# A change to a kernel

A Trainium2 kernel in Tile for eight cores. Each change is traced through the code before it is run; then its result is given, and at the end why.

## The reference

~~~python
import numpy as np
import jax
import jax.numpy as jnp
def _softmax(x, axis=-1):
    return jax.nn.softmax(x, axis=axis)
def _gelu(x):
    return jax.nn.gelu(x, approximate=True)
def _silu(x):
    return jax.nn.silu(x)
def _sigmoid(x):
    return jax.nn.sigmoid(x)
def _layernorm(x, axis=-1, eps=1e-05):
    m = jnp.mean(x, axis=axis, keepdims=True)
    v = jnp.var(x, axis=axis, keepdims=True)
    return (x - m) / jnp.sqrt(v + eps)
def _scatter_add(tgt, idx, src, axis=0):
    return tgt.at[idx].add(src)
def _segment_sum(src, seg, n):
    return jax.ops.segment_sum(src, seg, n)
kernel_name = 'mk_prb_d1_jaxref_r8_713634'
def setup_float32(seed: int=0):
    np.random.seed(seed)
    _w = jnp.asarray
    def _L0_attn_setup():
        import math
        import jax, jax.numpy as jnp
        import numpy as np
        D_MODEL = 128
        N_HEADS = 16
        HEAD_DIM = D_MODEL // N_HEADS
        def build_rope_cache(seq_len, head_dim):
            half = head_dim // 2
            inv_freq = 1.0 / 10000.0 ** (jnp.arange(half, dtype=jnp.float32) / half)
            pos = jnp.arange(seq_len, dtype=jnp.float32)
            angles = jnp.outer(pos, inv_freq)
            return (jnp.cos(angles)[None, None], jnp.sin(angles)[None, None])
        def apply_rope(x, cos, sin):
            half = x.shape[-1] // 2
            x1, x2 = (x[..., :half], x[..., half:])
            return jnp.concatenate((x1 * cos - x2 * sin, x1 * sin + x2 * cos), axis=-1)
        key = jax.random.key(0)
        ks = jax.random.split(key, 5)
        B, S = (2, 256)
        bound = 1.0 / math.sqrt(D_MODEL)
        x = jax.random.normal(ks[0], (B, S, D_MODEL), dtype=jnp.float32)
        qkv_w = jax.random.uniform(ks[1], (3 * D_MODEL, D_MODEL), minval=-bound, maxval=bound, dtype=jnp.float32)
        qkv_b = jax.random.uniform(ks[2], (3 * D_MODEL,), minval=-bound, maxval=bound, dtype=jnp.float32)
        out_w = jax.random.uniform(ks[3], (D_MODEL, D_MODEL), minval=-bound, maxval=bound, dtype=jnp.float32)
        out_b = jax.random.uniform(ks[4], (D_MODEL,), minval=-bound, maxval=bound, dtype=jnp.float32)
        return {'x': x, 'qkv_w': qkv_w, 'qkv_b': qkv_b, 'out_w': out_w, 'out_b': out_b}
    _L0_attn_in = _L0_attn_setup()
    def _L0_ffn_setup():
        import jax, jax.numpy as jnp
        import numpy as np
        TOP_K = 2
        key = jax.random.key(0)
        ks = jax.random.split(key, 6)
        B, S, D, F, E = (2, 256, 128, 512, 8)
        sd = 1.0 / np.sqrt(D)
        sf = 1.0 / np.sqrt(F)
        return {'x': jax.random.normal(ks[0], (B, S, D), jnp.float32), 'gate_w': jax.random.normal(ks[1], (D, E), jnp.float32) * sd, 'w1': jax.random.normal(ks[2], (E, D, F), jnp.float32) * sd, 'b1': jax.random.normal(ks[3], (E, F), jnp.float32) * 0.01, 'w2': jax.random.normal(ks[4], (E, F, D), jnp.float32) * sf, 'b2': jax.random.normal(ks[5], (E, D), jnp.float32) * 0.01}
    _L0_ffn_in = _L0_ffn_setup()
    _d = {'L0_attn_x': _L0_attn_in['x'], 'L0_attn_qkv_w': _L0_attn_in['qkv_w'], 'L0_attn_qkv_b': _L0_attn_in['qkv_b'], 'L0_attn_out_w': _L0_attn_in['out_w'], 'L0_attn_out_b': _L0_attn_in['out_b'], 'L0_ffn_gate_w': _L0_ffn_in['gate_w'], 'L0_ffn_w1': _L0_ffn_in['w1'], 'L0_ffn_b1': _L0_ffn_in['b1'], 'L0_ffn_w2': _L0_ffn_in['w2'], 'L0_ffn_b2': _L0_ffn_in['b2']}
    _x0 = _d['L0_attn_x']
    _d['L0_attn_x'] = jax.random.normal(jax.random.fold_in(jax.random.key(0), 1), (8, 512, 128), dtype=_x0.dtype)
    del _x0
    return _d
def reference_float32(L0_attn_x, L0_attn_qkv_w, L0_attn_qkv_b, L0_attn_out_w, L0_attn_out_b, L0_ffn_gate_w, L0_ffn_w1, L0_ffn_b1, L0_ffn_w2, L0_ffn_b2):
    def _L0_attn_ref(x, qkv_w, qkv_b, out_w, out_b):
        import math
        import jax, jax.numpy as jnp
        import numpy as np
        D_MODEL = 128
        N_HEADS = 16
        HEAD_DIM = D_MODEL // N_HEADS
        def build_rope_cache(seq_len, head_dim):
            half = head_dim // 2
            inv_freq = 1.0 / 10000.0 ** (jnp.arange(half, dtype=jnp.float32) / half)
            pos = jnp.arange(seq_len, dtype=jnp.float32)
            angles = jnp.outer(pos, inv_freq)
            return (jnp.cos(angles)[None, None], jnp.sin(angles)[None, None])
        def apply_rope(x, cos, sin):
            half = x.shape[-1] // 2
            x1, x2 = (x[..., :half], x[..., half:])
            return jnp.concatenate((x1 * cos - x2 * sin, x1 * sin + x2 * cos), axis=-1)
        B, S, D = x.shape
        H, Hd = (N_HEADS, HEAD_DIM)
        qkv = x @ qkv_w.T + qkv_b
        qkv = qkv.reshape(B, S, 3, H, Hd).transpose(2, 0, 3, 1, 4)
        q, k, v = (qkv[0], qkv[1], qkv[2])
        cos, sin = build_rope_cache(S, Hd)
        q = apply_rope(q, cos, sin)
        k = apply_rope(k, cos, sin)
        scores = jnp.einsum('bhqd,bhkd->bhqk', q, k) / math.sqrt(Hd)
        causal = jnp.triu(jnp.ones((S, S), dtype=bool), k=1)
        scores = jnp.where(causal, jnp.finfo(scores.dtype).min, scores)
        attn = jax.nn.softmax(scores, axis=-1)
        out = jnp.einsum('bhqk,bhkd->bhqd', attn, v)
        out = out.transpose(0, 2, 1, 3).reshape(B, S, D)
        return out @ out_w.T + out_b
    def _L0_ffn_ref(x, gate_w, w1, b1, w2, b2):
        import jax, jax.numpy as jnp
        import numpy as np
        TOP_K = 2
        B, S, D = x.shape
        T = B * S
        xf = x.reshape(T, D)
        gate_scores = jax.nn.softmax(xf @ gate_w, axis=-1)
        topk_scores, topk_idx = jax.lax.top_k(gate_scores, TOP_K)
        topk_scores = topk_scores / jnp.sum(topk_scores, axis=-1, keepdims=True)
        h = jax.nn.gelu(jnp.einsum('td,edf->etf', xf, w1) + b1[:, None, :], approximate=False)
        y = jnp.einsum('etf,efd->etd', h, w2) + b2[:, None, :]
        tok = jnp.arange(T)
        y_sel = y[topk_idx.T, tok[None, :]]
        out = jnp.einsum('kt,ktd->td', topk_scores.T, y_sel)
        return out.reshape(B, S, D)
    x = L0_attn_x
    xn = _layernorm(x, axis=-1)
    x = x + _L0_attn_ref(xn, L0_attn_qkv_w, L0_attn_qkv_b, L0_attn_out_w, L0_attn_out_b) + _L0_ffn_ref(xn, L0_ffn_gate_w, L0_ffn_w1, L0_ffn_b1, L0_ffn_w2, L0_ffn_b2)
    return x
_drawn_inputs = setup_float32
def setup_float32(seed=0):
    import zlib
    import numpy as np
    out = dict(_drawn_inputs(seed))
    spreads = {}
    factors = {'L0_ffn_b1': 8.0, 'L0_ffn_b2': 8.0}
    for name, (base, spread) in spreads.items():
        noise = np.random.default_rng([zlib.crc32(name.encode()), seed]).standard_normal(out[name].shape)
        drawn = base * np.exp(spread * noise) if base else spread * noise
        out[name] = jnp.asarray(drawn.astype(out[name].dtype))
    for name, factor in factors.items():
        out[name] = (out[name] * factor).astype(out[name].dtype)
    return out
def setup_inputs():
    return {k: jnp.asarray(v).astype(jnp.bfloat16) for k, v in setup_float32(0).items()}
def reference(**inputs):
    out = reference_float32(**{k: v.astype(jnp.float32) for k, v in inputs.items()})
    return jax.tree.map(lambda v: v.astype(jnp.bfloat16), out)
~~~

## The kernel

This version passes the check below.

~~~python
import numpy as np
import ml_dtypes
from contextlib import ExitStack
from concourse import bass, mybir
from concourse.libnrt import PhysicalAddress, logical_to_physical_core_id
from concourse.replica_groups import get_dma_mask_from_physical
BF = mybir.dt.bfloat16
F32 = mybir.dt.float32
U32 = mybir.dt.uint32
ACT = mybir.ActivationFunctionType
ALU = mybir.AluOpType
ENG = mybir.EngineType
S, D, H, HD = 512, 128, 16, 8
E, F = 8, 512
NT = S // 128
CAP = 56
SAFE = 64.0
BIG = 3.0e38
A_ID, A_CS, A_END = 0, 256, 768
B_TRI, B_HM, B_I8, B_IS, B_CS, B_END = 0, 128, 640, 648, 1160, 1672
def input_shard_spec():
    return {"L0_attn_x": (("core_a", "core_b", "hbm"), None, None)}
def _tables():
    half = HD // 2
    inv = (1.0 / 10000.0 ** (np.arange(half, dtype=np.float32) / half)).astype(np.float32)
    ang = np.outer(np.arange(S, dtype=np.float32), inv)
    cs = np.zeros((128, 2, S), np.float32)
    for p in range(128):
        cs[p, 0] = np.cos(ang[:, p % 4])
        cs[p, 1] = np.sin(ang[:, p % 4]) * (-1.0 if p % 8 < 4 else 1.0)
    a = np.zeros((128, A_END), np.float32)
    a[:, 0:128] = np.eye(128)
    for p in range(128):
        a[p ^ 4, 128 + p] = 1.0
    a[:, A_CS:] = cs[:, :, 0:256].reshape(128, 512)
    b = np.zeros((128, B_END), np.float32)
    k = np.arange(128)[:, None]
    q = np.arange(128)[None, :]
    b[:, B_TRI : B_TRI + 128] = k <= q
    for p in range(128):
        j = (p % 32) // 8
        b[p, B_HM + j * 128 : B_HM + (j + 1) * 128] = 1.0
    b[:, B_I8 : B_I8 + 8] = np.arange(8)
    s = np.arange(1, 65)
    b[:, B_IS : B_IS + 512] = np.repeat(np.where(s <= CAP, s, -1), 8)
    b[:, B_CS:] = cs[:, :, 256:512].reshape(128, 512)
    return a.astype(ml_dtypes.bfloat16), b.astype(ml_dtypes.bfloat16)
def _head_blocks():
    p = np.arange(128)
    return (p[:, None] // HD == p[None, :] // HD).astype(ml_dtypes.bfloat16)
def _phys(logical, node):
    return PhysicalAddress.from_phys(logical_to_physical_core_id(logical, node), node_id=node)
def _to_rank0(arm):
    dst = _phys(arm.logical - arm.logical % 8, arm.node_id_4)
    return dict(
        pid=dst.pnc,
        routing_id=dst.rid,
        dma_engine_mask=get_dma_mask_from_physical(arm.pa.phys, dst.phys),
    )
def kernel(tc, ins, outs):
    nc = tc.nc
    x_d = ins["L0_attn_x"]
    qkvw_d, qkvb_d = ins["L0_attn_qkv_w"], ins["L0_attn_qkv_b"]
    ow_d, ob_d = ins["L0_attn_out_w"], ins["L0_attn_out_b"]
    gw_d = ins["L0_ffn_gate_w"]
    w1_d, b1_d, w2_d, b2_d = ins["L0_ffn_w1"], ins["L0_ffn_b1"], ins["L0_ffn_w2"], ins["L0_ffn_b2"]
    out = outs[0]
    a_np, b_np = _tables()
    a_d = nc.inline_tensor(a_np, name="ctab_a")
    b_d = nc.inline_tensor(b_np, name="ctab_b")
    blk_d = nc.inline_tensor(_head_blocks(), name="cblk")
    z_d = nc.inline_tensor(np.zeros((1, E * F), ml_dtypes.bfloat16), name="czero")
    with ExitStack() as es:
        P = es.enter_context(tc.sbuf_pool(name="per", bufs=1))
        W = es.enter_context(tc.sbuf_pool(name="work", bufs=3))
        PS = es.enter_context(tc.psum_pool(name="ps", bufs=1))
        PM = es.enter_context(tc.psum_pool(name="pm", bufs=1))
        turn = {"n": 0, "other": 1}
        def pair_of(n):
            return n % 3 if n < 7 else (n + 1) % 3
        def psS(shape=(128, 2, 512), dt=F32, pair=None):
            if pair is None:
                pair = pair_of(turn["n"])
                turn["n"] += 1
            return PS.tile(list(shape), dt, name=f"psS{pair}", tag=f"psS{pair}")
        def psX(shape=(128, 2, 512), dt=F32):
            turn["other"] = 3 - turn["other"]
            return psS(shape, dt, pair_of(turn["n"] + turn["other"]))
        bank = {"last": 0, "held": None}
        def psM(shape, dt=F32, hold=False, same=False):
            b = 1 - (bank["last"] if bank["held"] is None else bank["held"])
            b = bank["last"] if same else b
            bank["last"] = b
            if hold:
                bank["held"] = b
            return PM.tile(shape, dt, name=f"psM{b}", tag=f"psM{b}")
        mm = nc.tensor.matmul
        V = nc.vector
        PO = nc.gpsimd
        x_sb = P.tile([128, NT, D], BF, name="x_sb")
        xr = x_d[0, :, :].rearrange("(c p) d -> p c d", p=128)
        ta = P.tile([128, A_END], BF, name="ta")
        tb = P.tile([128, B_END], BF, name="tb")
        wq_sb = P.tile([128, 2, D], BF, name="wq_sb")
        wvo_sb = P.tile([128, 2, D], BF, name="wvo_sb")
        gw_sb = P.tile([128, E], BF, name="gw_sb")
        w1_sb = P.tile([128, E, F], BF, name="w1_sb")
        w2_sb = P.tile([128, E, 4, D], BF, name="w2_sb")
        bq = P.tile([128, D], BF, name="bq")
        wl = P.tile([128, E, F], BF, name="wl")
        w1m = P.tile([128, E, F], BF, name="w1m")
        b2b = P.tile([128, 4, D], BF, name="b2b")
        b2r = P.tile([128, D], BF, name="b2r")
        ob = P.tile([128, D], BF, name="ob")
        xo = P.tile([128, 3, D], F32, name="xo")
        x3 = P.tile([64, 2, D], BF, name="x3")
        xo3 = P.tile([64, 2, D], F32, name="xo3")
        warm = P.tile([128, 512], BF, name="warm")
        blk = P.tile([128, 128], BF, name="blk")
        es.enter_context(tc.manual_schedule(engines={ENG.PE, ENG.Activation, ENG.DVE, ENG.SP, ENG.Pool}))
        nc.scalar.preload_act_table_set("natural_log_exp_and_others")
        V.memset(bq[:], 0.0)
        V.memset(warm[:], 0.0)
        nc.sync.dma_start(out=x_sb[:, 0:2, :], in_=xr[:, 0:2, :])
        nc.scalar.dma_start(out=ta[:], in_=a_d[:])
        nc.sync.dma_start(out=wq_sb[:], in_=qkvw_d[0:256, :].rearrange("(t p) d -> p t d", p=128))
        PO.dma_start(out=x_sb[:, 2:4, :], in_=xr[:, 2:4, :])
        nc.sync.dma_start(out=bq[0:6:2, :], in_=qkvb_d[:].rearrange("(t d) -> t d", t=3))
        bsrc = qkvb_d[:].rearrange("(t h f i) -> t h f i", t=3, f=2, i=4)
        bdst = bq[1:5:2, :].rearrange("p (h f i) -> p h f i", f=2, i=4)
        nc.scalar.dma_start(out=bdst[:, :, 0, :], in_=bsrc[0:2, :, 1, :])
        nc.scalar.dma_start(out=bdst[:, :, 1, :], in_=bsrc[0:2, :, 0, :])
        PO.dma_start(out=gw_sb[:], in_=gw_d[:, :])
        nc.sync.dma_start(out=tb[:], in_=b_d[:])
        nc.sync.dma_start(out=wvo_sb[:, 0, :], in_=qkvw_d[256:384, :])
        nc.sync.dma_start(out=wvo_sb[:, 1, :], in_=ow_d[:, :])
        eps = P.tile([128, 1], F32, name="eps")
        V.memset(eps[:], 1e-5)
        V.memset(b2r[:], 0.0)
        ones_mat = P.tile([128, 128], BF, name="ones_mat")
        V.memset(ones_mat[:], 1.0)
        vp = P.tile([128, NT, H, 9], BF, name="vp")
        PO.memset(vp[:], 1.0)
        PO.dma_start(out=blk[:], in_=blk_d[:])
        PO.dma_start(out=ob[:], in_=ob_d[:].unsqueeze(0).broadcast_to([128, D]))
        PO.dma_start(out=b2r[0:8, :], in_=b2_d[:, :])
        gatep = P.tile([128, NT, 8], BF, name="gatep")
        PO.dma_start(out=x3[:], in_=x_d[0, 384:512, :].rearrange("(p j) d -> p j d", j=2))
        nc.sync.dma_start(out=w1_sb[0:127, :, :], in_=w1_d[:, 0:127, :].rearrange("e d f -> d e f"))
        nc.sync.dma_start(out=w1_sb[127:128, :, :], in_=b1_d[:, :].unsqueeze(0))
        nc.sync.dma_start(out=wl[127:128, :, :].rearrange("p e f -> p (e f)"), in_=z_d[:])
        nc.sync.dma_start(out=wl[0:127, :, :], in_=w1_d[:, 127, :].unsqueeze(0).broadcast_to([127, E, F]))
        for p in range(2):
            nc.sync.dma_start(
                out=b2b[p * 64 : p * 64 + 64, :, :],
                in_=b2_d[:, :].rearrange("(e p) d -> p e d", p=2)[p : p + 1].broadcast_to([64, 4, D]),
            )
        nc.sync.dma_start(out=w2_sb[:], in_=w2_d[:, :, :].rearrange("e (c f) d -> f e c d", f=128))
        ident = ta[:, 0:128]
        idperm = ta[:, 0:256]
        csA = ta[:, A_CS:A_END].rearrange("p (s n) -> p s n", s=2)
        csB = tb[:, B_CS:B_END].rearrange("p (s n) -> p s n", s=2)
        tri = tb[:, B_TRI : B_TRI + 128]
        hmask = tb[:, B_HM : B_HM + 512].rearrange("p (j n) -> p j n", j=4)
        iota8 = tb[:, B_I8 : B_I8 + 8]
        iotas = tb[:, B_IS : B_IS + 512].rearrange("p (s e) -> p s e", e=8)
        pwarm = psM([128, 512])
        for _ in range(6):
            mm(pwarm[:], lhsT=warm[:, 0:128], rhs=warm[:], start=True, stop=True)
        st6 = P.tile([128, NT, 6], F32, name="st6")
        mv = P.tile([128, NT, 2], F32, name="mv")
        lnv = P.tile([128, NT], F32, name="lnv")
        rstd = P.tile([128, NT], F32, name="rstd")
        xn = P.tile([128, NT, D], BF, name="xn")
        xnT = P.tile([128, S], BF, name="xnT")
        xT = P.tile([128, S], BF, name="xT")
        wqk = P.tile([128, 2, 2, 128], BF, name="wqk")
        wvo = P.tile([128, 2, 128], BF, name="wvo")
        wvT, woT = wvo[:, 0, :], wvo[:, 1, :]
        def stats(c0):
            for c in (c0, c0 + 1):
                V.bn_stats(st6[:, c, :], x_sb[:, c, :])
            for c in (c0, c0 + 1):
                V.bn_aggr(mv[:, c, :], st6[:, c, :])
        def rst(c0):
            nc.scalar.activation(lnv[:, c0 : c0 + 2], mv[:, c0 : c0 + 2, 1], ACT.Ln, bias=eps[:])
            nc.scalar.activation(rstd[:, c0 : c0 + 2], lnv[:, c0 : c0 + 2], ACT.Exp, scale=-0.5)
        def norm(c0):
            for c in (c0, c0 + 1):
                V.tensor_scalar(
                    xn[:, c, :], x_sb[:, c, :], mv[:, c, 0:1], rstd[:, c : c + 1], op0=ALU.subtract, op1=ALU.mult
                )
        def trans(c0, src, dst, copy):
            px = psM([128, 2, 128], BF)
            for c in range(2):
                nc.tensor.transpose(px[:, c, :], src[:, c0 + c, :], ident)
            copy(dst[:, c0 * 128 : c0 * 128 + 256], px[:].rearrange("p c t -> p (c t)"))
        rot = P.tile([128, 2, S], BF, name="rot")
        qm = P.tile([128, 4, S], BF, name="qm")
        kT = rot[:, 1, :]
        def qk_bias(ts, pq4=None):
            if pq4 is None:
                pq4 = psS()[:].rearrange("p t (s n) -> p t s n", s=2)
            for t in ts:
                mm(
                    pq4[:, t, :, :],
                    lhsT=bq[:],
                    rhs=ident[:, 2 * t : 2 * t + 2].unsqueeze(2).broadcast_to([128, 2, 256]),
                    start=True,
                    stop=False,
                    skip_group_check=True,
                )
            return pq4
        def qk(c0, pq4):
            n0 = c0 * 128
            for t in range(2):
                for s in range(2):
                    mm(
                        pq4[:, t, s, :],
                        lhsT=wqk[:, t, s, :],
                        rhs=xnT[:, n0 : n0 + 256],
                        start=False,
                        stop=(s == 1),
                        skip_group_check=True,
                    )
            return pq4
        def rope_mul(c0, pq4, lo, n):
            c = csA if c0 == 0 else csB
            tt = W.tile([128, 2, 2, n], BF, name="tt")
            V.tensor_tensor(
                tt[:],
                pq4[:, :, :, lo : lo + n],
                c[:, :, lo : lo + n].unsqueeze(1).broadcast_to([128, 2, 2, n]),
                op=ALU.mult,
            )
            return tt
        def rope_add(c0, tt, lo, n, mid=lambda: None, eng=V):
            o = c0 * 128 + lo
            eng.tensor_tensor(rot[:, :, o : o + n], tt[:, :, 0, :], tt[:, :, 1, :], op=ALU.add)
            mid()
            eng.tensor_tensor(
                qm[:, :, o : o + n],
                rot[:, 0, o : o + n].unsqueeze(1).broadcast_to([128, 4, n]),
                hmask,
                op=ALU.mult,
            )
        def rope(c0, pq4, lo, n):
            rope_add(c0, rope_mul(c0, pq4, lo, n), lo, n)
        def vproj(c0, same=False):
            pv = psM([128, 4, 128], same=same)
            for c in range(2):
                n0 = (c0 + c) * 128
                mm(pv[:, c, :], lhsT=xnT[:, n0 : n0 + 128], rhs=wvT, start=True, stop=False)
                mm(pv[:, c, :], lhsT=ident[:, 4:5].broadcast_to([128, 128]), rhs=bq[:], start=False, stop=True)
            return pv
        def vcopy(c0, pv):
            V.tensor_copy(vp[:, c0 : c0 + 2, :, 0:8], pv[:, 0:2, :].rearrange("p c (h d) -> p c h d", d=8))
        scale = 1.0 / float(np.sqrt(HD))
        aT = P.tile([128, NT, 128], BF, name="aT")
        po_of = {}
        pend = []
        def keep_warm(o, first):
            mm(o, lhsT=warm[:, 0:128], rhs=warm[:, 0 : o.shape[-1]], start=first, stop=first, skip_group_check=True)
        def busy(n, cols=512):
            ps = psS()
            for _ in range(n):
                keep_warm(ps[:, 0, 0:cols], True)
            return ps
        def score_mm(qb, kb, gp, ps=None):
            ps = ps or psS()
            for gi in range(2):
                g = gp * 2 + gi
                mm(
                    ps[:, gi, :].rearrange("p (j q) -> p j q", j=4),
                    lhsT=kT[32 * g : 32 * g + 32, kb * 128 : (kb + 1) * 128],
                    rhs=qm[32 * g : 32 * g + 32, :, qb * 128 : (qb + 1) * 128],
                    start=True,
                    stop=True,
                )
            return ps
        def expo(qb, kb, gp, ps):
            pT = W.tile([128, 8, 128], BF, name="pT", bufs=8)
            nc.scalar.activation(pT[:], ps[:].rearrange("p g (j q) -> p (g j) q", j=4), ACT.Exp, scale=scale)
            if kb == qb:
                PO.affine_select(
                    pT[:],
                    pT[:],
                    pattern=[[0, 8], [1, 128]],
                    base=0,
                    channel_multiplier=-1,
                    compare_op=ALU.is_ge,
                    fill=0.0,
                )
            pend.append((qb, kb, gp, pT))
        def score(qb, kb, gp, ps=None):
            expo(qb, kb, gp, score_mm(qb, kb, gp, ps))
        def score2(qb, kb):
            pss = [score_mm(qb, kb, gp) for gp in range(2)]
            for gp in range(2):
                expo(qb, kb, gp, pss[gp])
        def open_po(qb, dummies=0):
            pb = psM([128, 512], hold=True)
            po_of[qb] = [pb[:, 0 : H * 9].rearrange("p (h d) -> p h d", d=9), 0, pb]
            for _ in range(dummies):
                keep_warm(pb[:], True)
        def av(n=1, dummies=0):
            for _ in range(n):
                qb, kb, gp, pT = pend.pop(0)
                if qb not in po_of:
                    open_po(qb)
                po, done, pb = po_of[qb]
                total = (qb + 1) * 2
                for hh in range(8):
                    mm(
                        po[:, gp * 8 + hh, :],
                        lhsT=pT[:, hh, :],
                        rhs=vp[:, kb, gp * 8 + hh, :],
                        start=(done == 0 and hh == 0),
                        stop=(done == total - 1 and hh == 7),
                        skip_group_check=True,
                    )
                po_of[qb][1] += 1
                for _ in range(dummies):
                    keep_warm(pb[:, 144:512], False)
        def finish(qb, mid=lambda: None):
            po = po_of[qb][0]
            bank["held"] = None
            rec = W.tile([128, H], F32, name="rec")
            V.reciprocal(rec[:], po[:, :, 8])
            mid()
            at = W.tile([128, H, 8], BF, name="at")
            V.tensor_tensor(at[:], po[:, :, 0:8], rec[:].unsqueeze(2).broadcast_to([128, H, 8]), op=ALU.mult)
            return at
        def finish_t(qb, at):
            pat = psM([128, 128], BF)
            nc.tensor.transpose(pat[:], at[:].rearrange("p h d -> p (h d)"), ident)
            V.tensor_copy(aT[:, qb, :], pat[:])
        gm = P.tile([128, 2, 128], BF, name="gm")
        chk = P.tile([1, 2], F32, name="chk")
        flag = P.tile([1, 2], mybir.dt.int32, name="flag")
        limit = SAFE / ((D + 1) * scale)
        def gram(pg):
            for t in range(2):
                mm(pg[:, t, :], lhsT=wqk[:, t, 0, :], rhs=wqk[:, t, 0, :], start=True, stop=False)
                mm(pg[:, t, :], lhsT=bq[:], rhs=bq[:], start=False, stop=True)
        def check_scores_mm(pc):
            for t in range(2):
                mm(
                    pc[:, t * H : (t + 1) * H],
                    lhsT=gm[:, t, :],
                    rhs=blk[:].rearrange("p (h d) -> p h d", d=HD)[:, :, 0],
                    start=True,
                    stop=True,
                    skip_group_check=True,
                )
        def check_cells(pc):
            V.tensor_reduce(chk[:, 0:1], pc, axis=mybir.AxisListType.X, op=ALU.max)
            yield
            V.tensor_scalar(flag[:, 0:1], chk[:, 0:1], CAP + 0.5, None, op0=ALU.is_gt)
        stats(0)
        rst(0)
        pw = psS()
        trans(0, x_sb, xT, nc.scalar.copy)
        for t in range(2):
            mm(pw[:, 0, t * 256 : (t + 1) * 256], lhsT=wq_sb[:, t, :], rhs=idperm, start=True, stop=True)
        norm(0)
        nc.scalar.copy(wqk[:].rearrange("p t s d -> p (t s d)"), pw[:, 0, :])
        pqA = qk_bias((0,))
        trans(0, xn, xnT, V.tensor_copy)
        qk_bias((1,), pqA)
        stats(2)
        qk(0, pqA)
        rst(2)
        rope(0, pqA, 0, 128)
        for t in range(2):
            mm(pw[:, 1, t * 128 : (t + 1) * 128], lhsT=wvo_sb[:, t, :], rhs=ident, start=True, stop=True)
        gram(pw[:, 1, 256:512].rearrange("p (t n) -> p t n", t=2))
        nc.scalar.copy(wvo[:].rearrange("p t d -> p (t d)"), pw[:, 1, 0:256])
        nc.scalar.activation(gm[:].rearrange("p t n -> p (t n)"), pw[:, 1, 256:512], ACT.Abs)
        trans(2, x_sb, xT, nc.scalar.copy)
        psg = psM([128, 512])
        psg8 = psg[:, 0 : (NT + 1) * 8].rearrange("p (c e) -> p c e", e=8)
        keep_warm(psg[:, 64:512], True)
        score2(0, 0)
        norm(2)
        ropeA = rope_mul(0, pqA, 128, 128)
        trans(2, xn, xnT, V.tensor_copy)
        for c in range(NT):
            mm(psg8[:, c, :], lhsT=xT[:, c * 128 : (c + 1) * 128], rhs=gw_sb[:], start=True, stop=True)
        mm(psg8[:, NT, :], lhsT=ones_mat[:], rhs=gw_sb[:], start=True, stop=True)
        lg = P.tile([128, NT, 8], F32, name="lg")
        sgw = P.tile([128, 8], F32, name="sgw")
        rope_add(0, ropeA, 128, 128, lambda: V.tensor_copy(sgw[:], psg8[:, NT, :]))
        pqB = qk_bias((0, 1))
        pvA = vproj(0, same=True)
        score2(1, 1)
        qk(2, pqB)
        V.tensor_tensor(
            lg[:],
            sgw[:].unsqueeze(1).broadcast_to([128, NT, 8]),
            mv[:, :, 0:1].broadcast_to([128, NT, 8]),
            op=ALU.mult,
        )
        vcopy(0, pvA)
        V.tensor_tensor(lg[:], psg8[:, 0:NT, :], lg[:], op=ALU.subtract)
        m8 = P.tile([128, NT, 8], F32, name="m8")
        i8 = P.tile([128, NT, 8], U32, name="i8")
        for c in range(NT):
            V.max(m8[:, c, :], lg[:, c, :])
        for c in range(NT):
            V.max_index(i8[:, c, :], m8[:, c, :], lg[:, c, :])
        ropeB0 = rope_mul(2, pqB, 0, 128)
        ropeB1 = rope_mul(2, pqB, 128, 128)
        PO.memset(xn[:, :, 127:128], 1.0)
        dd = P.tile([128, NT], F32, name="dd")
        idf = P.tile([128, NT, 2], F32, name="idf")
        eq = P.tile([128, NT, 2, 8], F32, name="eq")
        sel = P.tile([128, 2 * NT, 8], BF, name="sel")
        ed = P.tile([128, NT], F32, name="ed")
        gw12 = P.tile([128, NT, 2], F32, name="gw12")
        pos = P.tile([128, NT, 8], BF, name="pos")
        G = P.tile([128, NT, 64, 8], BF, name="G")
        Gw = P.tile([128, NT, 8, 64], BF, name="Gw")
        xgT = P.tile([128, E, NT, CAP], BF, name="xgT")
        def fold(e, eng=V):
            eng.tensor_tensor(w1m[:, e, :], w1_sb[:, e, :], wl[:, e, :], op=ALU.subtract)
        pvB = vproj(2)
        check_scores_mm(pvB[:, 2, 0:32])
        score(1, 0, 0)
        def diffs():
            V.tensor_tensor(dd[:], m8[:, :, 1], m8[:, :, 0], op=ALU.subtract)
            V.tensor_copy(idf[:], i8[:, :, 0:2])
            V.tensor_scalar(
                sel[:, NT:, :].rearrange("p c e -> p (c e)"), pvB[:, 2, 0:32], limit, 64.0, op0=ALU.is_gt, op1=ALU.mult
            )
        rope_add(2, ropeB0, 0, 128, diffs)
        open_po(0, 1)
        score(1, 0, 1, busy(1, 256))
        av(2)
        def picks():
            V.tensor_tensor(dd[:], dd[:], rstd[:], op=ALU.mult)
            V.tensor_tensor(
                eq[:],
                iota8.unsqueeze(1).unsqueeze(1).broadcast_to([128, NT, 2, 8]),
                idf[:].unsqueeze(3).broadcast_to([128, NT, 2, 8]),
                op=ALU.is_equal,
            )
        rope_add(2, ropeB1, 128, 128, eng=PO)
        score(2, 2, 0, busy(1, 256))
        picks()
        V.tensor_tensor(sel[:, 0:NT, :], eq[:, :, 0, :], eq[:, :, 1, :], op=ALU.add)
        vcopy(2, pvB)
        nc.scalar.activation(ed[:], dd[:], ACT.Exp)
        ps221 = busy(1)
        pp = psM([128, 128])
        mm(pp[:, 0:32], lhsT=tri, rhs=sel[:, 0:NT, :].rearrange("p c e -> p (c e)"), start=True, stop=True)
        mm(pp[0:1, 32:96], lhsT=ones_mat[:, 0:1], rhs=sel[:].rearrange("p c e -> p (c e)"), start=True, stop=True)
        score(2, 2, 1, ps221)
        at0 = finish(0)
        V.tensor_tensor(
            pos[:].rearrange("p c e -> p (c e)"),
            pp[:, 0:32],
            sel[:, 0:NT, :].rearrange("p c e -> p (c e)"),
            op=ALU.mult,
        )
        def onehot(c):
            V.tensor_tensor(
                G[:, c, :, :], iotas, pos[:, c, :].unsqueeze(1).broadcast_to([128, 64, 8]), op=ALU.is_equal
            )
        def weigh(eng, c):
            eng.tensor_tensor(
                Gw[:, c, :, :],
                G[:, c, :, :].rearrange("p s e -> p e s"),
                gatep[:, c, :].unsqueeze(2).broadcast_to([128, 8, 64]),
                op=ALU.mult,
            )
        pxg_of = {}
        def gather_mm(c):
            pxg = pxg_of[c] = psM([128, 64 * 8])
            mm(
                pxg[:, 0 : CAP * 8],
                lhsT=xn[:, c, :],
                rhs=G[:, c, 0:CAP, :].rearrange("p s e -> p (s e)"),
                start=True,
                stop=True,
            )
        def gather_copy(c):
            V.tensor_copy(
                xgT[:, :, c, :].rearrange("p e s -> p s e"),
                pxg_of[c][:, 0 : CAP * 8].rearrange("p (s e) -> p s e", e=8),
            )
        GT = P.tile([128, NT, 4, 128], BF, name="GT")
        ysb = P.tile([128, 4, NT, D], BF, name="ysb")
        hT = P.tile([128, E, 4 * NT * CAP + 8], BF, name="hT")
        PO.memset(hT[:, :, 4 * NT * CAP :], 0.0)
        def pairs(o, tok, rhs, start, stop):
            for j in range(2):
                mm(o[:, j, :], lhsT=tok[:, j::2], rhs=rhs, start=start, stop=stop, skip_group_check=True)
        def all_experts(x_add, pos):
            gres = P.tile([128, NT, 8], F32, name="gres")
            V.tensor_scalar(gres[:], pos[:], CAP + 0.5, None, op0=ALU.is_gt)
            V.tensor_tensor(gres[:], gres[:], gatep[:], op=ALU.mult)
            V.memset(x_add[:], 0.0)
            xa = P.tile([128, S], BF, name="xa")
            px = psX([128, NT, 128], BF)
            for c in range(NT):
                nc.tensor.transpose(px[:, c, :], xn[:, c, :], ident)
            V.tensor_copy(xa[:], px[:].rearrange("p c t -> p (c t)"))
            hs = P.tile([128, 4, S], BF, name="hs")
            w1s = P.tile([128, E, F], BF, name="w1s")
            V.tensor_tensor(w1s[:], w1_sb[:], wl[:], op=ALU.subtract)
            w1c = w1s[:].rearrange("p e (f n) -> p (e f) n", f=4)
            with tc.For_i(0, E, 1) as e:
                with tc.For_i(0, 4, 1) as f:
                    ph = psX()
                    mm(ph[:, 0, :], lhsT=w1c[:, bass.ds(e * 4 + f, 1), :], rhs=xa[:], start=True, stop=True)
                    nc.scalar.activation(hs[:, bass.ds(f, 1), :], ph[:, 0:1, :], ACT.Gelu)
                with tc.For_i(0, NT, 1) as c:
                    py = psX([128, D])
                    for f in range(4):
                        mm(
                            py[:],
                            lhsT=hs[:, f, bass.ds(c * 128, 128)],
                            rhs=w2_sb[:, bass.ds(e, 1), f, :],
                            start=(f == 0),
                            stop=False,
                        )
                    mm(
                        py[:],
                        lhsT=ident[:, bass.ds(e, 1)].broadcast_to([128, 128]),
                        rhs=b2r[:],
                        start=False,
                        stop=True,
                    )
                    yg = W.tile([128, 1, D], F32, name="yg", bufs=2)
                    V.tensor_tensor(
                        yg[:],
                        py[:].unsqueeze(1),
                        gres[:, bass.ds(c, 1), bass.ds(e, 1)].broadcast_to([128, 1, D]),
                        op=ALU.mult,
                    )
                    V.tensor_tensor(x_add[:, bass.ds(c, 1), :], x_add[:, bass.ds(c, 1), :], yg[:], op=ALU.add)
            V.tensor_tensor(xo[:], xo[:], x_add[:, 0:3, :], op=ALU.add)
            xb = P.tile([128, D], BF, name="xb")
            V.tensor_copy(xb[:], x_add[:, 3, :])
            px = psX([64, 2, D])
            pairs(px, ident, xb[:], True, True)
            V.tensor_tensor(xo3[:], xo3[:], px[:], op=ALU.add)
        def safe_attention(x_add):
            neg = P.tile([128, 128], BF, name="neg")
            V.tensor_scalar(neg[:], tri, -1.0, BIG, op0=ALU.add, op1=ALU.mult)
            cm = P.tile([128, NT, S], BF, name="cm")
            V.memset(cm[:], -BIG)
            pn = psX([128, 128], BF)
            nc.tensor.transpose(pn[:], neg[:], ident)
            for qb in range(NT):
                V.tensor_copy(cm[:, qb, qb * 128 : (qb + 1) * 128], pn[:])
                if qb:
                    V.memset(cm[:, qb, 0 : qb * 128], 0.0)
            qh = P.tile([128, S], BF, name="qh")
            asl = P.tile([128, NT, H, HD], BF, name="asl")
            hcol = blk[:].rearrange("p (h d) -> p h d", d=HD)
            with tc.For_i(0, H, 1) as h:
                V.tensor_tensor(qh[:], rot[:, 0, :], hcol[:, bass.ds(h, 1), 0].broadcast_to([128, S]), op=ALU.mult)
                with tc.For_i(0, NT, 1) as qb:
                    sc = psX()
                    mm(sc[:, 0, :], lhsT=qh[:, bass.ds(qb * 128, 128)], rhs=kT, start=True, stop=True)
                    ss = W.tile([128, 1, S], F32, name="ss", bufs=2)
                    V.tensor_tensor(ss[:], sc[:, 0:1, :], cm[:, bass.ds(qb, 1), :], op=ALU.add)
                    nm = W.tile([128, 2], F32, name="nm", bufs=2)
                    V.tensor_reduce(nm[:, 0:1], ss[:], axis=mybir.AxisListType.XY, op=ALU.max)
                    V.tensor_scalar(nm[:, 0:1], nm[:, 0:1], -scale, None, op0=ALU.mult)
                    pe = W.tile([128, NT, 128], BF, name="pe", bufs=2)
                    nc.scalar.activation(
                        pe[:].rearrange("p c n -> p (c n)"), ss[:, 0, :], ACT.Exp, scale=scale, bias=nm[:, 0:1]
                    )
                    pt = psX([128, NT, 128], BF)
                    for c in range(NT):
                        nc.tensor.transpose(pt[:, c, :], pe[:, c, :], ident)
                    pts = W.tile([128, NT, 128], BF, name="pts", bufs=2)
                    V.tensor_copy(pts[:], pt[:])
                    po = psX([128, 9])
                    for c in range(NT):
                        mm(
                            po[:],
                            lhsT=pts[:, c, :],
                            rhs=vp[:, c, bass.ds(h, 1), :],
                            start=(c == 0),
                            stop=(c == NT - 1),
                        )
                    V.reciprocal(nm[:, 1:2], po[:, 8:9])
                    V.tensor_tensor(
                        asl[:, bass.ds(qb, 1), bass.ds(h, 1), :].rearrange("p a b d -> p (a b) d"),
                        po[:, 0:8].unsqueeze(1),
                        nm[:, 1:2].unsqueeze(2).broadcast_to([128, 1, 8]),
                        op=ALU.mult,
                    )
            for qb in range(NT):
                pt = psX([128, 128], BF)
                nc.tensor.transpose(pt[:], asl[:, qb, :, :].rearrange("p h d -> p (h d)"), ident)
                V.tensor_copy(qh[:, qb * 128 : (qb + 1) * 128], pt[:])
                if qb == 3:
                    pf = psX([64, 2, D])
                    pairs(pf, qh[:, 384:512], woT, True, True)
                    V.tensor_tensor(xo3[:], pf[:], xo3[:], op=ALU.add)
                else:
                    pf = psX([128, D])
                    mm(pf[:], lhsT=qh[:, qb * 128 : (qb + 1) * 128], rhs=woT, start=True, stop=True)
                    V.tensor_tensor(xo[:, qb, :], pf[:], xo[:, qb, :], op=ALU.add)
            for at in (at0, at1):
                V.memset(at[:], 0.0)
            for _, _, _, pT in pend:
                V.memset(pT[:], 1.0)
            V.memset(vp[:, :, :, 0:8], 0.0)
            V.memset(qm[:, :, 384:512], 0.0)
        def up(e, ph=None):
            ph = ph or psS()
            phr = ph[:].rearrange("p a (f n) -> p (a f) n", f=2)[:, :, 0 : NT * CAP]
            for fc in range(4):
                mm(
                    phr[:, fc, :],
                    lhsT=w1m[:, e, fc * 128 : (fc + 1) * 128],
                    rhs=xgT[:, e, :, :].rearrange("p c s -> p (c s)"),
                    start=True,
                    stop=True,
                )
            nc.scalar.activation(
                hT[:, e, 0 : 4 * NT * CAP].rearrange("p (f n) -> p f n", f=4), phr, ACT.Gelu
            )
        def down_mm(e2, cp):
            py = psM([128, 2, D])
            for ci in range(2):
                c = cp * 2 + ci
                for fc in range(4):
                    for p in range(2):
                        lo = fc * NT * CAP + c * CAP
                        mm(
                            py[p * 64 : p * 64 + 64, ci, :],
                            lhsT=hT[:, e2 * 2 + p, lo : lo + 64],
                            rhs=w2_sb[:, e2 * 2 + p, fc, :],
                            start=(fc == 0),
                            stop=(fc == 3),
                        )
            return py
        def down_copy(e2, cp, py):
            V.tensor_tensor(
                ysb[:, e2, cp * 2 : cp * 2 + 2, :],
                py[:],
                b2b[:, e2, :].unsqueeze(1).broadcast_to([128, 2, D]),
                op=ALU.add,
            )
        def down(e2, cp):
            down_copy(e2, cp, down_mm(e2, cp))
        def scat_mm(cp):
            pgt = psM([128, 2, 4, 128], BF)
            for ci in range(2):
                c = cp * 2 + ci
                for e2 in range(4):
                    nc.tensor.transpose(
                        pgt[:, ci, e2, :], Gw[:, c, 2 * e2 : 2 * e2 + 2, :].rearrange("p e s -> p (e s)"), ident
                    )
            return pgt
        def scat_copy(cp, pgt):
            V.tensor_copy(GT[:, cp * 2 : cp * 2 + 2, :, :], pgt[:])
        def scat(cp):
            scat_copy(cp, scat_mm(cp))
        score(2, 0, 0, busy(1))
        av(2)
        onehot(0)
        cells = check_cells(pp[0:1, 32:96])
        next(cells)
        gather_mm(0)
        score(2, 0, 1)
        onehot(1)
        for _ in cells:
            pass
        V.tensor_scalar(dd[:], ed[:], 1.0, None, op0=ALU.add)
        onehot(2)
        gather_copy(0)
        score(2, 1, 0)
        ps211 = busy(1)
        gather_mm(1)
        V.reciprocal(gw12[:, :, 0], dd[:])
        V.tensor_tensor(gw12[:, :, 1], gw12[:, :, 0], ed[:], op=ALU.mult)
        onehot(3)
        av(2)
        gather_copy(1)
        keep_warm(ps211[:, 0, :], True)
        score(2, 1, 1, ps211)
        gather_mm(2)
        at1 = finish(1)
        gather_copy(2)
        gather_mm(3)
        gather_copy(3)
        fold(0, PO)
        fold(1, PO)
        PO.tensor_tensor(eq[:], eq[:], gw12[:].unsqueeze(3).broadcast_to([128, NT, 2, 8]), op=ALU.mult)
        PO.tensor_tensor(gatep[:], eq[:, :, 0, :], eq[:, :, 1, :], op=ALU.add)
        PO.tensor_tensor(xo[:], x_sb[:, 0:3, :], ob[:].unsqueeze(1).broadcast_to([128, 3, D]), op=ALU.add)
        PO.tensor_tensor(xo3[:], x3[:], ob[0:64, :].unsqueeze(1).broadcast_to([64, 2, D]), op=ALU.add)
        need = nc.values_load(
            flag[0:1, 0:1], min_val=0, max_val=1, skip_runtime_bounds_check_because="written as a comparison result"
        )
        with tc.If(need > 0):
            x_add = P.tile([128, NT, D], F32, name="x_add")
            pc = psX([128, 32])
            mm(
                pc[0:1, :],
                lhsT=ones_mat[:, 0:1],
                rhs=sel[:, NT:, :].rearrange("p c e -> p (c e)"),
                start=True,
                stop=True,
            )
            V.tensor_reduce(chk[:, 1:2], pc[0:1, :], axis=mybir.AxisListType.X, op=ALU.max)
            V.tensor_scalar(flag[:, 1:2], chk[:, 1:2], 0.5, None, op0=ALU.is_gt)
            unsafe = nc.values_load(
                flag[0:1, 1:2], min_val=0, max_val=1, skip_runtime_bounds_check_because="written as a comparison result"
            )
            all_experts(x_add, pos)
            with tc.If(unsafe > 0):
                safe_attention(x_add)
        for c in range(NT):
            weigh(PO, c)
        up(0)
        fold(2)
        up(1)
        fold(3)
        av(2)
        finish_t(0, at0)
        up(2)
        fold(4)
        finish_t(1, at1)
        av(2)
        up(3)
        fold(5)
        fold(6)
        fold(7)
        av(2)
        at2 = finish(2)
        up(4)
        up(5)
        down(0, 0)
        up(6)
        scat(0)
        up(7)
        finish_t(2, at2)
        down(0, 1)
        score2(3, 3)
        down(1, 0)
        down(1, 1)
        down(2, 0)
        down(2, 1)
        score2(3, 0)
        down(3, 0)
        down(3, 1)
        scat(1)
        score2(3, 1)
        res = P.tile([128, 3, D], BF, name="res")
        res3 = P.tile([64, 2, D], BF, name="res3")
        acc3 = P.tile([64, 2, D], F32, name="acc3")
        def combine(c):
            pf = psM([128, D])
            mm(pf[:], lhsT=aT[:, c, :], rhs=woT, start=True, stop=False)
            for e2 in range(4):
                mm(pf[:], lhsT=GT[:, c, e2, :], rhs=ysb[:, e2, c, :], start=False, stop=(e2 == 3))
            V.tensor_tensor(res[:, c, :], pf[:], xo[:, c, :], op=ALU.add)
        def combine3():
            pf = psM([64, 2, D])
            for j in range(2):
                for e2 in range(4):
                    mm(pf[:, j, :], lhsT=GT[:, 3, e2, j::2], rhs=ysb[:, e2, 3, :], start=(e2 == 0), stop=(e2 == 3))
            V.tensor_tensor(acc3[:], pf[:], xo3[:], op=ALU.add)
        combine(0)
        combine(1)
        av(2)
        score2(3, 2)
        combine(2)
        av(2)
        combine3()
        av(2)
        av(2)
        at3 = finish(3)
        finish_t(3, at3)
        pf = psM([64, 2, D])
        pairs(pf, aT[:, 3, :], woT, True, True)
        V.tensor_tensor(res3[:], pf[:], acc3[:], op=ALU.add)
        gath = P.tile([128, 8, 3, D], BF, name="gath")
        gath3 = P.tile([64, 8, 2 * D], BF, name="gath3")
        res3f = res3[:].rearrange("p j d -> p (j d)")
        od = out[:, 0:384, :].rearrange("b (c p) d -> p b c d", p=128)
        od3 = out[:, 384:512, :].rearrange("b (p j) d -> p b (j d)", j=2)
        with tc.collective(replica_groups=[list(range(8))], shared_outs=[gath[:], gath3[:]], sems=NT) as cc:
            for arm in tc.SwitchCoreId([ENG.Pool, ENG.SP], n=128):
                r = arm.logical % 8
                if r != 0:
                    for qb in range(3):
                        cc.remote_dma(gath[:, r, qb, :], res[:, qb, :], remote_sem=cc.sems[qb], **_to_rank0(arm))
                    cc.remote_dma(gath3[:, r, :], res3f, remote_sem=cc.sems[3], **_to_rank0(arm))
                else:
                    cc.wait_entry_barrier(synchronizes=[])
                    n = 0
                    for s in range(1, 8):
                        sp = _phys(arm.logical + s, arm.node_id_4)
                        n += bin(get_dma_mask_from_physical(sp.phys, arm.pa.phys)).count("1")
                    for qb in range(3):
                        nc.sync.dma_start(out=od[:, 0, qb, :], in_=res[:, qb, :])
                        cc.wait_inc(cc.sems[qb], n, acquire=[gath[:, 1:8, qb, :]])
                        nc.sync.dma_start(out=od[:, 1:8, qb, :], in_=gath[:, 1:8, qb, :])
                    nc.sync.dma_start(out=od3[:, 0, :], in_=res3f)
                    cc.wait_inc(cc.sems[3], n, acquire=[gath3[:, 1:8, :]])
                    nc.sync.dma_start(out=od3[:, 1:8, :], in_=gath3[:, 1:8, :])
~~~

## The check

Each version is built for the chip and then run in the instruction-level simulator with its race detector on. The run must end, and the outputs must be finite and agree with the reference within bounds. A version can fail by a data race, a semaphore race, a deadlock, NaN or inf, wrong values, a read of memory that it has not written, or a refusal by the build. The simulator fills memory that was never written with NaN and refuses most reads of bytes that still belong to an earlier tile. Tile gives a tile its slot at its first write; tiles of one tag take their slots in the order in which the code first writes them, while other ready work may be reordered; a deadlock over slots is found when the kernel is built.

## Change 1, to the kernel above

~~~diff
--- before.py
+++ after.py
@@ -113,8 +113,6 @@
         b2r = P.tile([128, D], BF, name="b2r")
         ob = P.tile([128, D], BF, name="ob")
         xo = P.tile([128, 3, D], F32, name="xo")
-        x3 = P.tile([64, 2, D], BF, name="x3")
-        xo3 = P.tile([64, 2, D], F32, name="xo3")
         warm = P.tile([128, 512], BF, name="warm")
         blk = P.tile([128, 128], BF, name="blk")
         es.enter_context(tc.manual_schedule(engines={ENG.PE, ENG.Activation, ENG.DVE, ENG.SP, ENG.Pool}))
@@ -145,7 +143,6 @@
         PO.dma_start(out=ob[:], in_=ob_d[:].unsqueeze(0).broadcast_to([128, D]))
         PO.dma_start(out=b2r[0:8, :], in_=b2_d[:, :])
         gatep = P.tile([128, NT, 8], BF, name="gatep")
-        PO.dma_start(out=x3[:], in_=x_d[0, 384:512, :].rearrange("(p j) d -> p j d", j=2))
         nc.sync.dma_start(out=w1_sb[0:127, :, :], in_=w1_d[:, 0:127, :].rearrange("e d f -> d e f"))
         nc.sync.dma_start(out=w1_sb[127:128, :, :], in_=b1_d[:, :].unsqueeze(0))
         nc.sync.dma_start(out=wl[127:128, :, :].rearrange("p e f -> p (e f)"), in_=z_d[:])
@@ -331,8 +328,8 @@
             at = W.tile([128, H, 8], BF, name="at")
             V.tensor_tensor(at[:], po[:, :, 0:8], rec[:].unsqueeze(2).broadcast_to([128, H, 8]), op=ALU.mult)
             return at
-        def finish_t(qb, at):
-            pat = psM([128, 128], BF)
+        def finish_t(qb, at, pat=None):
+            pat = pat or psM([128, 128], BF)
             nc.tensor.transpose(pat[:], at[:].rearrange("p h d -> p (h d)"), ident)
             V.tensor_copy(aT[:, qb, :], pat[:])
         gm = P.tile([128, 2, 128], BF, name="gm")
@@ -541,11 +538,7 @@
                     )
                     V.tensor_tensor(x_add[:, bass.ds(c, 1), :], x_add[:, bass.ds(c, 1), :], yg[:], op=ALU.add)
             V.tensor_tensor(xo[:], xo[:], x_add[:, 0:3, :], op=ALU.add)
-            xb = P.tile([128, D], BF, name="xb")
-            V.tensor_copy(xb[:], x_add[:, 3, :])
-            px = psX([64, 2, D])
-            pairs(px, ident, xb[:], True, True)
-            V.tensor_tensor(xo3[:], xo3[:], px[:], op=ALU.add)
+            V.tensor_tensor(x_sb[:, 3, :], x_sb[:, 3, :], x_add[:, 3, :], op=ALU.add)
         def safe_attention(x_add):
             neg = P.tile([128, 128], BF, name="neg")
             V.tensor_scalar(neg[:], tri, -1.0, BIG, op0=ALU.add, op1=ALU.mult)
@@ -599,14 +592,10 @@
                 pt = psX([128, 128], BF)
                 nc.tensor.transpose(pt[:], asl[:, qb, :, :].rearrange("p h d -> p (h d)"), ident)
                 V.tensor_copy(qh[:, qb * 128 : (qb + 1) * 128], pt[:])
-                if qb == 3:
-                    pf = psX([64, 2, D])
-                    pairs(pf, qh[:, 384:512], woT, True, True)
-                    V.tensor_tensor(xo3[:], pf[:], xo3[:], op=ALU.add)
-                else:
-                    pf = psX([128, D])
-                    mm(pf[:], lhsT=qh[:, qb * 128 : (qb + 1) * 128], rhs=woT, start=True, stop=True)
-                    V.tensor_tensor(xo[:, qb, :], pf[:], xo[:, qb, :], op=ALU.add)
+                pf = psX([128, D])
+                mm(pf[:], lhsT=qh[:, qb * 128 : (qb + 1) * 128], rhs=woT, start=True, stop=True)
+                dst = x_sb[:, 3, :] if qb == 3 else xo[:, qb, :]
+                V.tensor_tensor(dst, pf[:], dst, op=ALU.add)
             for at in (at0, at1):
                 V.memset(at[:], 0.0)
             for _, _, _, pT in pend:
@@ -697,7 +686,6 @@
         PO.tensor_tensor(eq[:], eq[:], gw12[:].unsqueeze(3).broadcast_to([128, NT, 2, 8]), op=ALU.mult)
         PO.tensor_tensor(gatep[:], eq[:, :, 0, :], eq[:, :, 1, :], op=ALU.add)
         PO.tensor_tensor(xo[:], x_sb[:, 0:3, :], ob[:].unsqueeze(1).broadcast_to([128, 3, D]), op=ALU.add)
-        PO.tensor_tensor(xo3[:], x3[:], ob[0:64, :].unsqueeze(1).broadcast_to([64, 2, D]), op=ALU.add)
         need = nc.values_load(
             flag[0:1, 0:1], min_val=0, max_val=1, skip_runtime_bounds_check_because="written as a comparison result"
         )
@@ -739,11 +727,11 @@
         at2 = finish(2)
         up(4)
         up(5)
+        finish_t(2, at2)
         down(0, 0)
         up(6)
         scat(0)
         up(7)
-        finish_t(2, at2)
         down(0, 1)
         score2(3, 3)
         down(1, 0)
@@ -753,11 +741,10 @@
         score2(3, 0)
         down(3, 0)
         down(3, 1)
+        score2(3, 1)
         scat(1)
-        score2(3, 1)
         res = P.tile([128, 3, D], BF, name="res")
         res3 = P.tile([64, 2, D], BF, name="res3")
-        acc3 = P.tile([64, 2, D], F32, name="acc3")
         def combine(c):
             pf = psM([128, D])
             mm(pf[:], lhsT=aT[:, c, :], rhs=woT, start=True, stop=False)
@@ -766,24 +753,33 @@
             V.tensor_tensor(res[:, c, :], pf[:], xo[:, c, :], op=ALU.add)
         def combine3():
             pf = psM([64, 2, D])
+            pairs(pf, ident, x_sb[:, 3, :], True, False)
             for j in range(2):
-                for e2 in range(4):
-                    mm(pf[:, j, :], lhsT=GT[:, 3, e2, j::2], rhs=ysb[:, e2, 3, :], start=(e2 == 0), stop=(e2 == 3))
-            V.tensor_tensor(acc3[:], pf[:], xo3[:], op=ALU.add)
+                mm(
+                    pf[:, j, :],
+                    lhsT=ident[:, 0:1].broadcast_to([128, 64]),
+                    rhs=ob[:],
+                    start=False,
+                    stop=False,
+                    skip_group_check=True,
+                )
+            for e2 in range(4):
+                pairs(pf, GT[:, 3, e2, :], ysb[:, e2, 3, :], False, False)
+            return pf
         combine(0)
         combine(1)
         av(2)
         score2(3, 2)
         combine(2)
         av(2)
-        combine3()
+        pf3 = combine3()
         av(2)
         av(2)
         at3 = finish(3)
-        finish_t(3, at3)
-        pf = psM([64, 2, D])
-        pairs(pf, aT[:, 3, :], woT, True, True)
-        V.tensor_tensor(res3[:], pf[:], acc3[:], op=ALU.add)
+        finish_t(3, at3, psS([128, 128], BF))
+        pairs(pf3, aT[:, 3, :], woT, False, True)
+        nc.scalar.copy(res3[:, 0, :], pf3[:, 0, :])
+        V.tensor_copy(res3[:, 1, :], pf3[:, 1, :])
         gath = P.tile([128, 8, 3, D], BF, name="gath")
         gath3 = P.tile([64, 8, 2 * D], BF, name="gath3")
         res3f = res3[:].rearrange("p j d -> p (j d)")
~~~

### Trace

1. Hunks in the diff's order.
   - Tiles `x3` and `xo3` go, with the Pool-queue DMA that filled `x3`.
   - `finish_t` takes an optional PSUM tile `pat`.
   - `all_experts` adds block 3 into `x_sb[:, 3, :]` instead of `xo3`, dropping `xb` and one `psX` tile.
   - `safe_attention` treats `qb == 3` like the others, with `dst = x_sb[:, 3, :]`.
   - The Pool add producing `xo3` goes.
   - `finish_t(2, at2)` moves from after `up(7)` to after `up(5)`, on the psM tags.
   - `score2(3, 1)` moves in front of `scat(1)`; `acc3` goes.
   - `combine3` now opens one PSUM group `pf` of `[64, 2, D]` F32 with residual, bias and four expert products, and returns it.
   - The tail puts the last transpose into a psS tile, adds the output projection into `pf3`, and evacuates `j = 0` on ScalarE and `j = 1` on VectorE.

2. Removed names. Is `x3`, `xo3`, `xb` or `acc3` still read anywhere? Their readers were the Pool add, the two fallback branches and the old `combine3`/tail; every one is in a deleted line. The SBUF total shrinks, so no space sum is due.

3. `finish_t(qb, at, pat=None)` with `pat = pat or psM([128, 128], BF)`. The same truth test on a tile stands in `ph = ph or psS()`. At the end `psS([128, 128], BF)` takes the next pair tag. Its last users are score tiles, read by `expo` on ScalarE. For `at3` to exist, all eight `av` units of block 3 must have run, and these consume every exponential, so the slot's earlier reads precede the transpose. A bf16 transpose into a bf16 tile matches its input dtype, with unit step and an even count.

4. The fallback writes. `V.tensor_tensor(x_sb[:, 3, :], x_sb[:, 3, :], x_add[:, 3, :], op=ALU.add)` is elementwise over identical access patterns, bf16 with F32, all in SBUF. Other readers of `x_sb[:, 3, :]` are `bn_stats`, `norm(2)` and `trans(2, x_sb, ...)`, all traced earlier, and Tile derives the orderings from tile accesses. The later reader is `combine3`, traced after the If. In `safe_attention`, `pf` is F32 PSUM and is the only PSUM input, so VectorE's limit of one is kept. An extra bf16 rounding of the residual is small. Nothing breaks here.

5. `finish_t(2, at2)` earlier. `at2 = finish(2)` clears `bank["held"]` beforehand, so psM alternates freely: `finish_t(2)` takes a bank, `down(0, 0)` the other, `scat(0)` the first again. Each is a PE write followed immediately by its VectorE copy. No tile is held across another of its own tag, so no slot cycle appears.

6. `score2(3, 1)` before `scat(1)`. How many `pT` slots are live? After `av(2)` before `finish(2)`, the list `pend` has handed over all six units of block 2. Then (3,3), (3,0), (3,1) make 6 of 8 buffers. `av(2)` pops two, and `score2(3, 2)` brings it back to 6. Eight suffice.

7. psM banks in the tail. `combine(0)` and `combine(1)` alternate. `av(2)` calls `open_po(3)` with `hold=True`, say on bank b. `combine(2)` then takes 1-b, and `combine3` also takes 1-b, after `combine(2)`'s VectorE add. `pf3` remains live on 1-b while `av` writes b. `finish_t(3)` uses psS, so it does not need 1-b. If it used psM it would have needed that slot, and the new argument avoids it. No deadlock.

8. Index check on `combine3`. `pairs` uses `tok[:, j::2]`, so for `ident` output row m takes token 384 + 2m + j, which agrees with `od3`'s `(p j)` layout. `ident[:, 0:1].broadcast_to([128, 64])` is 1 at partition 0 only, so the bias product yields `ob[0, :]` on each of the 64 rows. Shapes: K = 128, M = 64, N = 128. All legal, and `ob` is filled by its DMA.

9. Group flags in `combine3`, by hand. `pf` is `[64, 2, 128]` F32, that is 1024 bytes per partition, within one 2 KiB bank; both `j` halves cover partitions 0-63, quadrants 0 and 1. `pairs(pf, ident, x_sb[:, 3, :], True, False)` runs
   `for j in range(2): mm(o[:, j, :], ..., start=start, ...)`:
   - j = 0, start=True: bits of the bank in quadrants 0-1 are cleared; columns 0-127 receive x for even tokens; their bits are set.
   - j = 1, start=True: does it clear only columns 128-255? The Trainium skill's PSUM page says a starting matmul clears the written-bits of the whole 2 KiB bank over the quadrants it writes, not the data. So bits of columns 0-127 become clear again. Columns 128-255 receive x for odd tokens; their bits are set.

10. Next, the bias matmuls, both `start=False`. For j = 0 the bits of columns 0-127 are clear, so the matmul overwrites: x for even tokens is replaced by `ob`, and the bits are set. For j = 1 the bits are set, so it adds: x + ob. The four expert passes and the final `pairs(pf3, aT[:, 3, :], woT, False, True)` find all bits set and add. Final even rows: ob + experts + attention. Final odd rows: x + ob + experts + attention.

11. Can something restore the lost half? Only TensorE changes these bits, and no matmul adds `x_sb` again: `xo` covers blocks 0-2 only, and the `xo3` add is gone. PE issue order is fixed by the text under the manual schedule, and the skill's TensorE page says matmuls start and complete in program order, so the clear always falls between the j = 0 write and its bias. `skip_group_check=True` in `pairs` and in the bias call silences a check on the interleaved groups. By contrast, `av` raises start only at `done == 0 and hh == 0`, and the old `combine3` ran each j group to its end before the next began, so the old form did not meet this.

12. Size of the error. The residual `x` is drawn from a unit normal, and 64 of each core's 512 tokens lose it. That is an error of order 1 on an eighth of the outputs, all finite.

13. The split evacuation. `nc.scalar.copy(res3[:, 0, :], pf3[:, 0, :])` and `V.tensor_copy(res3[:, 1, :], pf3[:, 1, :])` read one bank and the same quadrants, on two engines. The PSUM page counts even read against read as a collision. Tile serializes two engines on one bank within a tensor, so they do not overlap. The two writes in `res3` are disjoint, and the remote DMA reads `res3f` afterwards under tracked dependencies.

14. Weighing. Slots, shapes, orders and the split read hold. The one fault is the second `start=True` in the bank of an open group, certain on every schedule and every core. It gives finite outputs in which tokens 384, 386, ..., 510 lack their residual. The forecast is wrong values at the comparison.

Verdict before the run: it gives wrong values (chance of passing: 4 in 100).

### Result

The version gave wrong values.

~~~text
AssertionError: relative error 3.178432e-01 > 2e-2
assert 0.31784316952365843 < 0.02
~~~

## Trying a fix

Steps 9 and 10 found it: the second start=True in `combine3` makes the bias overwrite the even tokens' residual. Relative error 0.318 against 2e-2 fits an eighth of the tokens lacking a unit-size term: sqrt(1/8) is 0.354 before dividing by the output's size. Only the bank's first matmul may start.

~~~diff
--- before.py
+++ after.py
@@ -493,5 +493,12 @@
         def pairs(o, tok, rhs, start, stop):
             for j in range(2):
-                mm(o[:, j, :], lhsT=tok[:, j::2], rhs=rhs, start=start, stop=stop, skip_group_check=True)
+                mm(
+                    o[:, j, :],
+                    lhsT=tok[:, j::2],
+                    rhs=rhs,
+                    start=(start and j == 0),
+                    stop=stop,
+                    skip_group_check=True,
+                )
         def all_experts(x_add, pos):
             gres = P.tile([128, NT, 8], F32, name="gres")
~~~

The j = 0 matmul clears the bank's bits in quadrants 0 and 1. The j = 1 matmul finds columns 128-255 clear and overwrites them, and every later matmul adds to both halves. `av` already opens its bank this way. After the change, `combine3` is the only caller of `pairs` that passes start=True. No tile, slot or order moves. The remaining risk is a second fault hidden by the wrong values, which the step-by-step trace makes unlikely. Chance of passing: 94 in 100.

The patched version passed the check.

The run confirms that with `start=(start and j == 0)` the outputs agree with the reference within bounds; the patched version was not run on a chip. The patch cures the fault: the second start is gone from the program and no check is loosened. It adds no order and gives up no part of the change. No other printed call of `pairs` opens a group. The run does not show whether the fallback under `tc.If` was taken.

## Why change 1 failed

The deciding rule comes from the Trainium skill's PSUM page: a matmul without the start flag adds where the written-bit is set and overwrites where it is clear, and a starting matmul clears the bits of its whole bank over the quadrants it writes. In the kernel before the change, `pairs` ran only with `True, True`, where nothing accumulates.

A chip would be harmed: the page reports this clear as measured on trn2, with no error raised (this kernel on a chip: not run).

The trace in hindsight. The forecast of the trace was right; steps 9 and 10 decided it. Step 7 is false in "If it used psM it would have needed that slot": `combine3` leaves `bank["last"]` at 1-b and `finish(3)` sets `bank["held"]` to None, so `psM` would pick b, not 1-b. Step 3 is false in "The same truth test on a tile stands in `ph = ph or psS()`": every printed `up(...)` call omits `ph`, so that line never tests a tile; `ps = ps or psS()` does, as in `score(2, 2, 0, busy(1, 256))`. Step 11's PE order "fixed by the text" rests on an unprinted scheduler. The patched version passed with the slots, orders and split read of steps 3 to 7 and 13 unchanged, so the check found no second fault in them.

To carry over. When separate accumulations are opened in column ranges of one PSUM bank before either is finished, count the starting matmuls per bank and quadrant: only the first may carry the start flag.
